# Reordering of the pipeline's fill and drain slots, and a reworked PSUM-bank wait for the query/key projections

A Trainium2 kernel in raw Bass, reviewed for correctness before it was run.

## The reference

~~~python
import numpy as np
import jax
import jax.numpy as jnp
def _softmax(x, axis=-1):
    return jax.nn.softmax(x, axis=axis)
def _gelu(x):
    return jax.nn.gelu(x, approximate=True)
def _silu(x):
    return jax.nn.silu(x)
def _sigmoid(x):
    return jax.nn.sigmoid(x)
def _layernorm(x, axis=-1, eps=1e-05):
    m = jnp.mean(x, axis=axis, keepdims=True)
    v = jnp.var(x, axis=axis, keepdims=True)
    return (x - m) / jnp.sqrt(v + eps)
def _scatter_add(tgt, idx, src, axis=0):
    return tgt.at[idx].add(src)
def _segment_sum(src, seg, n):
    return jax.ops.segment_sum(src, seg, n)
kernel_name = 'mk_adj_preln_d1_adj_r2_2ffb13'
def setup_inputs(seed: int=0):
    np.random.seed(seed)
    _w = jnp.asarray
    def _rec_inputs():
        import jax
        import jax.numpy as jnp
        _gk = jax.random.key(seed)
        x = -0.0001538 + 1 * jax.random.normal(jax.random.fold_in(_gk, 1), (64, 128, 384), jnp.float32)
        _a = jax.random.bernoulli(jax.random.fold_in(_gk, 2), 0.125, (64, 128, 128))
        _af = _a.astype(jnp.float32)
        _af = _af * jax.random.uniform(jax.random.fold_in(_gk, 3), (64, 128, 128), jnp.float32, 0.05, 0.999992)
        adj = _af
        return (x, adj)
    x, adj = _rec_inputs()
    def _L0_gnn_setup():
        import jax, jax.numpy as jnp
        import numpy as np
        B, N, D, H = (8, 512, 384, 12)
        HD = D // H
        def _split_heads(x):
            b, n, _ = x.shape
            return x.reshape(b, n, H, HD).transpose(0, 2, 1, 3)
        key = jax.random.key(seed)
        ks = jax.random.split(key, 10)
        input_graph = jax.random.normal(ks[0], (B, N, D), dtype=jnp.float32)
        u = jax.random.uniform(ks[1], (B, N, N), dtype=jnp.float32)
        keep = jax.random.uniform(ks[2], (B, N, N)) < 0.15
        adj = jnp.where(keep, u, 0.0)
        s = 1.0 / np.sqrt(D)
        Wq = jax.random.normal(ks[3], (D, D), dtype=jnp.float32) * s
        bq = jnp.zeros((D,), dtype=jnp.float32)
        Wk = jax.random.normal(ks[4], (D, D), dtype=jnp.float32) * s
        bk = jnp.zeros((D,), dtype=jnp.float32)
        Wv = jax.random.normal(ks[5], (D, D), dtype=jnp.float32) * s
        bv = jnp.zeros((D,), dtype=jnp.float32)
        beta = jnp.asarray(0.1, dtype=jnp.float32)
        return {'input_graph': input_graph, 'adj': adj, 'Wq': Wq, 'bq': bq, 'Wk': Wk, 'bk': bk, 'Wv': Wv, 'bv': bv, 'beta': beta}
    _L0_gnn_all = _L0_gnn_setup()
    _L0_gnn_in = {k: v for k, v in _L0_gnn_all.items() if k in ('Wq', 'bq', 'Wk', 'bk', 'Wv', 'bv', 'beta')}
    del _L0_gnn_all
    return {'x': x, 'adj': adj, 'L0_gnn_Wq': _L0_gnn_in['Wq'], 'L0_gnn_bq': _L0_gnn_in['bq'], 'L0_gnn_Wk': _L0_gnn_in['Wk'], 'L0_gnn_bk': _L0_gnn_in['bk'], 'L0_gnn_Wv': _L0_gnn_in['Wv'], 'L0_gnn_bv': _L0_gnn_in['bv'], 'L0_gnn_beta': _L0_gnn_in['beta']}
def reference(x, adj, L0_gnn_Wq, L0_gnn_bq, L0_gnn_Wk, L0_gnn_bk, L0_gnn_Wv, L0_gnn_bv, L0_gnn_beta):
    import jax
    import jax.numpy as jnp
    def _L0_gnn_ref(input_graph, adj, Wq, bq, Wk, bk, Wv, bv, beta):
        import jax, jax.numpy as jnp
        import numpy as np
        B, N, D, H = (8, 512, 384, 12)
        HD = D // H
        def _split_heads(x):
            b, n, _ = x.shape
            return x.reshape(b, n, H, HD).transpose(0, 2, 1, 3)
        q = _split_heads(input_graph @ Wq + bq)
        k = _split_heads(input_graph @ Wk + bk)
        v = _split_heads(input_graph @ Wv + bv)
        scores = jnp.einsum('bhqd,bhkd->bhqk', q, k) / jnp.sqrt(jnp.asarray(HD, input_graph.dtype))
        adj_e = adj[:, None, :, :]
        scores = scores + beta * adj_e
        scores = jnp.where(adj_e > 0, scores, jnp.asarray(-9000000000000000.0, scores.dtype))
        probs = jax.nn.softmax(scores, axis=-1)
        out = jnp.einsum('bhqk,bhkd->bhqd', probs, v)
        return out.transpose(0, 2, 1, 3).reshape(input_graph.shape[0], input_graph.shape[1], D)
    h = jnp.maximum(_layernorm(x, axis=-1), 0.0)
    x = x + _L0_gnn_ref(h, adj, L0_gnn_Wq, L0_gnn_bq, L0_gnn_Wk, L0_gnn_bk, L0_gnn_Wv, L0_gnn_bv, L0_gnn_beta)
    return x
_drawn_inputs = setup_inputs
def setup_inputs(seed=0):
    import zlib
    import numpy as np
    out = dict(_drawn_inputs(seed))
    spreads = {'L0_gnn_bq': (0.0, 0.8), 'L0_gnn_bk': (0.0, 0.8), 'L0_gnn_bv': (0.0, 0.1)}
    factors = {}
    for name, (base, spread) in spreads.items():
        noise = np.random.default_rng([zlib.crc32(name.encode()), seed]).standard_normal(out[name].shape)
        drawn = base * np.exp(spread * noise) if base else spread * noise
        out[name] = jnp.asarray(drawn.astype(out[name].dtype))
    for name, factor in factors.items():
        out[name] = (out[name] * factor).astype(out[name].dtype)
    return out
~~~

## The kernel before

This version passed the check below.

~~~python
from contextlib import ExitStack
import concourse.bass as bass
from concourse import mybir
F32 = mybir.dt.float32
F32R = mybir.dt.float32r
ALU = mybir.AluOpType
ACT = mybir.ActivationFunctionType
AX = mybir.AxisListType
HEADS = 12
GROUP = 4
EPS = 1e-5
MASKED = -9.0e15
RING = 4
QK_UNITS = 6
UNIT_A = [0, 2, 4, 5]
UNIT_B = [1, 3]
def gnn_attention(nc, x, adj, wq, bq, wk, bk, wv, bv, beta, out):
    B, N, D = x.shape
    HD = D // HEADS
    P = 128
    KC = D // P
    HC = P // HD
    NG = B // GROUP
    SCALE = float(HD) ** -0.5
    assert N == P and D % P == 0 and P % HD == 0 and KC == 3 and HC == 4 and NG == 16
    FIRST_LOOP, LAST_LOOP = 2, NG - 3
    x_v = x.rearrange("(g s) t d -> t g s d", s=GROUP)
    adj_v = adj.rearrange("(g s) q k -> q g s k", s=GROUP)
    with ExitStack() as ctx:
        def sb(name, shape, dt=F32):
            return ctx.enter_context(nc.sbuf_tensor(name, shape, dt))
        def pb(name, shape):
            return ctx.enter_context(nc.psum_tensor(name, shape, F32))
        def sem(name):
            return ctx.enter_context(nc.semaphore(name))
        w_raw = sb("w_raw", [P, KC, 3 * D])
        w_hi = sb("w_hi", [P, KC, 3 * D], F32R)
        w_lo = sb("w_lo", [P, KC, 3 * D], F32R)
        ident = sb("ident", [P, P])
        bq_raw = sb("bq_raw", [P, KC])
        bq_scaled = sb("bq_scaled", [P, KC])
        bk_col = sb("bk_col", [P, KC])
        bv_rows = sb("bv_rows", [P, D])
        beta_col = sb("beta_col", [P, 1])
        minus_half = sb("minus_half", [P, 1])
        eps_col = sb("eps_col", [P, 1])
        x_ring = sb("x_ring", [P, RING * GROUP * D])
        bn6 = sb("bn6", [P, GROUP, 6])
        meanvar = sb("meanvar", [P, GROUP, 2])
        var_eps = sb("var_eps", [P, GROUP])
        rstd = sb("rstd", [P, GROUP])
        xhat = sb("xhat", [P, GROUP, D])
        h_hi = [sb(f"h_hi{i}", [P, KC, GROUP * N], F32R) for i in range(2)]
        h_lo = [sb(f"h_lo{i}", [P, KC, GROUP * N], F32R) for i in range(2)]
        qk = [sb(f"qk{i}", [P, QK_UNITS, GROUP * N]) for i in range(2)]
        adj_in = [sb(f"adj_in{i}", [P, GROUP, N]) for i in range(2)]
        mask_term = sb("mask_term", [P, GROUP, N])
        bias = [sb(f"bias{i}", [P, GROUP, N]) for i in range(2)]
        probs = sb("probs", [P, 2, HC, KC, N])
        v = sb("v", [P, 2, D])
        negmax = sb("negmax", [P, 2, HEADS])
        rowsum = sb("rowsum", [P, 2, HEADS])
        rinv = sb("rinv", [P, HEADS])
        probsT = sb("probsT", [P, KC, HC * N])
        outT = sb("outT", [P, D])
        y = sb("y", [P, 2, D])
        S_ps = pb("S_ps", [P, HC, 512])
        PT_ps = pb("PT_ps", [P, 2, 512])
        G_ps = pb("G_ps", [P, 2, 512])
        outT_ps = S_ps[:, 0, 0:D]
        out_ps = PT_ps[:, 1, 0:D]
        w_loaded, const_loaded = [sem(f"w_loaded{c}") for c in range(3)], sem("const_loaded")
        ident_zeroed, ident_ready = sem("ident_zeroed"), sem("ident_ready")
        consts_set = sem("consts_set")
        w_hi_ready, w_lo_ready = sem("w_hi_ready"), sem("w_lo_ready")
        bq_ready = sem("bq_ready")
        x_loaded = [sem(f"x_loaded{i}") for i in range(2)]
        adj_loaded = [sem(f"adj_loaded{i}") for i in range(2)]
        bn6_ready, stats_ready, eps_added, rstd_ready = sem("bn6_ready"), sem("stats_ready"), sem("eps_added"), sem("rstd_ready")
        xhat_ready, hT_in_psum = sem("xhat_ready"), sem("hT_in_psum")
        h_hi_stored, h_lo_stored = sem("h_hi_stored"), sem("h_lo_stored")
        qk_in_psum, qk_stored = sem("qk_in_psum"), sem("qk_stored")
        mask_ready, bias_ready = sem("mask_ready"), sem("bias_ready")
        v_in_psum, v_stored = sem("v_in_psum"), sem("v_stored")
        scores_in_psum, masked, negmax_ready = sem("scores_in_psum"), sem("masked"), sem("negmax_ready")
        probs_ready = [sem(f"probs_ready{m}") for m in range(KC)]
        pT_in_psum = [sem(f"pT_in_psum{m}") for m in range(KC)]
        pT_stored = [sem(f"pT_stored{m}") for m in range(KC)]
        pv_done = [sem(f"pv_done{m}") for m in range(KC)]
        outT_stored, out_in_psum = sem("outT_stored"), sem("out_in_psum")
        rinv_ready, normalised, y_ready = sem("rinv_ready"), sem("normalised"), sem("y_ready")
        out_written = [sem(f"out_written{i}") for i in range(2)]
        class Slot:
            def __init__(self, i, off, s):
                self.i, self.off, self.s = i, off, s
                self.static = isinstance(i, int)
                n = 2 * i + off if self.static else FIRST_LOOP
                self.T = -1 <= n <= NG - 2
                self.P = 0 <= n <= NG - 1
                self.A = 1 <= n <= NG
                self.O = 0 <= 4 * (n - 1) + s - 1 < B
                self.par = off % 2
                self.t = self.count(1)
                self.a = self.count(-1)
                self.o = self.a - 1
                if self.static and not self.T:
                    self.t = B
                if self.static and n > NG:
                    self.a = B
            def count(self, d):
                return 8 * self.i + (4 * (self.off + d) + self.s)
            def groups(self, d):
                return 2 * self.i + (self.off + d)
            def pairs(self, d):
                return self.i + ((self.off + d) // 2 + 1)
            def units(self, u):
                return 12 * self.i + (QK_UNITS * self.off + u)
            def ring(self, d, s=0):
                half, low = (self.off + d) // 2, (self.off + d) % 2
                return ((self.i + half) % (RING // 2)) * (2 * GROUP * D) + (low * GROUP + s) * D
        def hT_bank(z):
            if z.static and not z.A:
                return S_ps[:, z.s, 0:D]
            return G_ps[:, 0 if z.s < 2 else 1, 0:D]
        def started(count):
            return not isinstance(count, int) or count > 0
        def slots(eng, body):
            for n in range(-1, FIRST_LOOP):
                for s in range(GROUP):
                    body(Slot(n // 2, n % 2, s))
            with eng.Fori(FIRST_LOOP // 2, (LAST_LOOP + 1) // 2) as i:
                for off in range(2):
                    for s in range(GROUP):
                        body(Slot(i, off, s))
            for n in range(LAST_LOOP + 1, NG + 1):
                for s in range(GROUP):
                    body(Slot(n // 2, n % 2, s))
            body(Slot((NG + 1) // 2, (NG + 1) % 2, 0))
        block = ctx.enter_context(nc.Block())
        @block.sync
        def _(sp):
            sp.dma_start(x_ring[:, 0:GROUP * D].rearrange("p (s d) -> p s d", s=GROUP), x_v[:, 0, :, :]).then_inc(x_loaded[0], 16)
            for c, w in enumerate((wq, wk, wv)):
                sp.dma_start(w_raw[:, :, c * D:(c + 1) * D], w.rearrange("(k p) n -> p k n", p=P)).then_inc(w_loaded[c], 16)
            with nc.allow_non_contiguous_dma(reason="bias columns, once"):
                sp.dma_start(bq_raw[:, :], bq.rearrange("(m p) -> p m", p=P)).then_inc(const_loaded, 16)
                sp.dma_start(bk_col[:, :], bk.rearrange("(m p) -> p m", p=P)).then_inc(const_loaded, 16)
            sp.dma_start(bv_rows[:, :], bv.rearrange("(a n) -> a n", a=1).broadcast_to([P, D])).then_inc(const_loaded, 16)
            sp.dma_start(beta_col[:, :], beta.rearrange("(a n) -> a n", a=1).broadcast_to([P, 1])).then_inc(const_loaded, 16)
            def slot(z):
                if z.O:
                    sp.wait_ge(y_ready, z.o + 1)
                    sp.dma_start(out[bass.ds(z.o, 1), :, :].rearrange("b t d -> t (b d)"),
                                 y[:, (z.s - 1) % 2, :]).then_inc(out_written[(z.s - 1) % 2], 16)
                if z.T and z.s == 0:
                    if started(z.groups(0)):
                        sp.wait_ge(bias_ready, z.groups(0))
                    sp.dma_start(adj_in[(z.par + 1) % 2][:, :, :],
                                 adj_v[:, bass.ds(z.groups(1), 1), :, :].rearrange("q g s k -> q (g s) k")).then_inc(adj_loaded[(z.par + 1) % 2], 16)
                    if not (z.static and z.groups(2) >= NG):
                        if started(z.t):
                            sp.wait_ge(stats_ready, z.t)
                        if started(z.count(-1)):
                            sp.wait_ge(y_ready, z.count(-1))
                        sp.dma_start(x_ring[:, bass.ds(z.ring(2), GROUP * D)].rearrange("p (s d) -> p s d", s=GROUP),
                                     x_v[:, bass.ds(z.groups(2), 1), :, :].rearrange("t g s d -> t (g s) d")).then_inc(x_loaded[z.par], 16)
            slots(sp, slot)
            for q in out_written:
                sp.wait_ge(q, 16 * B // 2)
        @block.gpsimd
        def _(pool):
            nc.gpsimd.memset(minus_half[:, :], -0.5).then_inc(consts_set, 1)
            nc.gpsimd.memset(eps_col[:, :], EPS).then_inc(consts_set, 1)
            nc.gpsimd.memset(ident[:, :], 0.0).then_inc(ident_zeroed, 1)
            pool.wait_ge(ident_zeroed, 1)
            nc.gpsimd.affine_select(out=ident[:, :], in_=ident[:, :], compare_op=ALU.not_equal, fill=1.0, base=0,
                                    pattern=[[-1, P]], channel_multiplier=1).then_inc(ident_ready, 1)
            pool.wait_ge(consts_set, 2)
            def slot(z):
                e = z.s
                if z.T:
                    pool.wait_ge(stats_ready, z.t + 1)
                    nc.gpsimd.tensor_tensor(var_eps[:, e:e + 1], meanvar[:, e, 1:2], eps_col[:, :], ALU.add).then_inc(eps_added, 1)
                    pool.wait_ge(eps_added, z.t + 1)
                    if started(z.t - 3):
                        pool.wait_ge(xhat_ready, z.t - 3)
                    nc.gpsimd.tensor_tensor(rstd[:, e:e + 1], var_eps[:, e:e + 1], minus_half[:, :], ALU.pow).then_inc(rstd_ready, 1)
                if z.O:
                    e = (z.s - 1) % 2
                    xs = x_ring[:, bass.ds(z.ring(-1, z.s - 1) if z.s else z.ring(-2, GROUP - 1), D)]
                    pool.wait_ge(normalised, z.o + 1)
                    nc.gpsimd.tensor_tensor(y[:, e, :], y[:, e, :], xs, ALU.add).then_inc(y_ready, 1)
            slots(pool, slot)
        @block.scalar
        def _(act):
            def weights_high(c):
                act.wait_ge(w_loaded[c], 16)
                nc.scalar.copy(w_hi[:, :, c * D:(c + 1) * D], w_raw[:, :, c * D:(c + 1) * D]).then_inc(w_hi_ready, 1)
            weights_high(0)
            weights_high(1)
            def store_probsT(z, m):
                act.wait_ge(pT_in_psum[m], z.o + 1)
                if started(z.o):
                    act.wait_ge(pv_done[m], z.o)
                nc.scalar.copy(probsT[:, m, :], PT_ps[:, m % 2, :]).then_inc(pT_stored[m], 1)
            def store_qk(z, u):
                bank = G_ps[:, 0 if u in UNIT_A else 1, :]
                act.wait_ge(qk_in_psum, z.units(u + 1))
                if started(z.count(-1) - z.s):
                    act.wait_ge(scores_in_psum, z.count(-1) - z.s)
                if u < KC:
                    nc.scalar.activation(qk[z.par][:, u, :], bank, ACT.Identity, bias=bq_scaled[:, u:u + 1],
                                         scale=SCALE).then_inc(qk_stored, 1)
                else:
                    nc.scalar.activation(qk[z.par][:, u, :], bank, ACT.Identity,
                                         bias=bk_col[:, u - KC:u - KC + 1]).then_inc(qk_stored, 1)
            def exponentials(z, m):
                e = z.s % 2
                if m == 0:
                    act.wait_ge(negmax_ready, z.a + 1)
                    if started(z.a - 1):
                        act.wait_ge(rinv_ready, z.a - 1)
                for j in range(HC):
                    s = probs[:, e, j, m, :]
                    last = nc.scalar.activation(s, s, ACT.Exp, bias=negmax[:, e, j * KC + m:j * KC + m + 1],
                                                accum_out=rowsum[:, e, m * HC + j:m * HC + j + 1])
                last.then_inc(probs_ready[m], 1)
            def high_part(z):
                act.wait_ge(hT_in_psum, z.t + 1)
                nc.scalar.activation(h_hi[(z.par + 1) % 2][:, :, z.s * N:(z.s + 1) * N],
                                     hT_bank(z).rearrange("p (k t) -> p k t", k=KC), ACT.Relu).then_inc(h_hi_stored, 1)
            def slot(z):
                if z.O:
                    for m in range(KC):
                        store_probsT(z, m)
                if z.A:
                    exponentials(z, 0)
                if z.P:
                    store_qk(z, UNIT_A[z.s])
                if z.T and z.s >= 2:
                    high_part(z)
                if z.A:
                    exponentials(z, 1)
                    exponentials(z, 2)
                if z.P and z.s < 2:
                    store_qk(z, UNIT_B[z.s])
                if z.T and z.s < 2:
                    high_part(z)
                if z.static and z.T and not z.P and z.s == GROUP - 1:
                    weights_high(2)
                    act.wait_ge(const_loaded, 64)
                    nc.scalar.mul(bq_scaled[:, :], bq_raw[:, :], SCALE).then_inc(bq_ready, 1)
                    act.wait_ge(bq_ready, 1)
            slots(act, slot)
        @block.vector
        def _(dve):
            def weights_low(c):
                dve.wait_ge(w_hi_ready, c + 1)
                ws = slice(c * D, (c + 1) * D)
                nc.vector.tensor_tensor(w_lo[:, :, ws], w_raw[:, :, ws], w_hi[:, :, ws].bitcast(F32), ALU.subtract).then_inc(w_lo_ready, 1)
            def statistics(z):
                if z.s == 0:
                    dve.wait_ge(x_loaded[(z.par + 1) % 2], 16 * z.pairs(1))
                nc.vector.bn_stats(bn6[:, z.s, :], x_ring[:, bass.ds(z.ring(1, z.s), D)]).then_inc(bn6_ready, 1)
                dve.wait_ge(bn6_ready, 1).then_inc(bn6_ready, -1)
                nc.vector.bn_aggr(meanvar[:, z.s, :], bn6[:, z.s, :]).then_inc(stats_ready, 1)
            def normalise(z):
                dve.wait_ge(rstd_ready, z.t + 1)
                if started(z.t - 3):
                    dve.wait_ge(hT_in_psum, z.t - 3)
                nc.vector.tensor_scalar(xhat[:, z.s, :], x_ring[:, bass.ds(z.ring(1, z.s), D)], meanvar[:, z.s, 0:1],
                                        rstd[:, z.s:z.s + 1], ALU.subtract, ALU.mult).then_inc(xhat_ready, 1)
            def low_part(z):
                hs = slice(z.s * N, (z.s + 1) * N)
                dve.wait_ge(h_hi_stored, z.t + 1)
                nc.vector.scalar_tensor_tensor(out=h_lo[(z.par + 1) % 2][:, :, hs], in0=hT_bank(z).rearrange("p (k t) -> p k t", k=KC),
                                               scalar=0.0, in1=h_hi[(z.par + 1) % 2][:, :, hs].bitcast(F32),
                                               op0=ALU.max, op1=ALU.subtract).then_inc(h_lo_stored, 1)
            def slot(z):
                e, eo = z.s % 2, (z.s - 1) % 2
                ahead = z.static and z.T and not z.A
                first = ahead and not z.P
                if ahead and z.s == 0:
                    group = [Slot(z.i, z.off, s) for s in range(GROUP)]
                    for w in group:
                        statistics(w)
                    for w in group:
                        normalise(w)
                    if first:
                        weights_low(0)
                if z.A:
                    dve.wait_ge(scores_in_psum, z.a + 1)
                    if z.s == 0:
                        dve.wait_ge(bias_ready, z.groups(0))
                    if started(z.a - 1):
                        dve.wait_ge(pT_in_psum[2], z.a - 1)
                    nc.vector.tensor_tensor(probs[:, e, :, :, :], S_ps[:, :, 0:KC * N].rearrange("p j (m k) -> p j m k", m=KC),
                                            bias[(z.par + 1) % 2][:, z.s, :].unsqueeze(1).unsqueeze(1).broadcast_to([P, HC, KC, N]),
                                            ALU.add).then_inc(masked, 1)
                    dve.wait_ge(masked, z.a + 1)
                    nc.vector.tensor_reduce(negmax[:, e, :], probs[:, e, :, :, :].rearrange("p j m k -> p (j m) k"), axis=AX.X,
                                            op=ALU.max, negate=True).then_inc(negmax_ready, 1)
                    dve.wait_ge(v_in_psum, z.a + 1)
                    if started(z.a - 1):
                        dve.wait_ge(pv_done[2], z.a - 1)
                    nc.vector.tensor_tensor(v[:, e, :], G_ps[:, 1, 0:D], bv_rows[:, :], ALU.add).then_inc(v_stored, 1)
                if z.T and z.A:
                    statistics(z)
                if z.T and z.A and not z.O:
                    normalise(z)
                if z.O:
                    dve.wait_ge(pv_done[2], z.o + 1)
                    if started(z.o):
                        dve.wait_ge(out_in_psum, z.o)
                    nc.vector.tensor_copy(outT[:, :], outT_ps).then_inc(outT_stored, 1)
                    dve.wait_ge(probs_ready[2], z.o + 1)
                    if started(z.o):
                        dve.wait_ge(normalised, z.o)
                    nc.vector.reciprocal(rinv[:, :], rowsum[:, eo, :]).then_inc(rinv_ready, 1)
                    if z.T:
                        normalise(z)
                    dve.wait_ge(rinv_ready, z.o + 1)
                    dve.wait_ge(out_in_psum, z.o + 1)
                    if z.s == 0:
                        done = 4 * z.i + (2 * (z.off - 1) - 1)
                    else:
                        done = 4 * z.i + (2 * (z.off - 1) + (z.s - 1) // 2)
                    if started(done):
                        dve.wait_ge(out_written[eo], 16 * done)
                    nc.vector.tensor_tensor(y[:, eo, :].rearrange("p (h d) -> p h d", d=HD), out_ps.rearrange("p (h d) -> p h d", d=HD),
                                            rinv[:, :].unsqueeze(2).broadcast_to([P, HEADS, HD]), ALU.mult).then_inc(normalised, 1)
                if z.T:
                    low_part(z)
                if first and z.s == GROUP - 1:
                    weights_low(1)
                    weights_low(2)
                    dve.wait_ge(const_loaded, 64)
                if z.P and z.s == GROUP - 1:
                    dve.wait_ge(adj_loaded[z.par], 16 * z.pairs(0))
                    if started(z.groups(0)):
                        dve.wait_ge(bias_ready, z.groups(0))
                    nc.vector.tensor_scalar(mask_term[:, :, :], adj_in[z.par][:, :, :], 0.0, MASKED, ALU.is_le, ALU.mult).then_inc(mask_ready, 1)
                    dve.wait_ge(mask_ready, z.groups(1))
                    if started(z.count(-1) - z.s):
                        dve.wait_ge(masked, z.count(-1) - z.s)
                    nc.vector.scalar_tensor_tensor(out=bias[z.par][:, :, :], in0=adj_in[z.par][:, :, :], scalar=beta_col[:, 0:1],
                                                   in1=mask_term[:, :, :], op0=ALU.mult, op1=ALU.add).then_inc(bias_ready, 1)
            slots(dve, slot)
        @block.tensor
        def _(pe):
            pe.wait_ge(ident_ready, 1)
            def terms(par, k, cols, rows):
                hi, lo = h_hi[par], h_lo[par]
                return ((w_hi[:, k, cols], hi[:, k, rows]), (w_lo[:, k, cols], hi[:, k, rows]), (w_hi[:, k, cols], lo[:, k, rows]))
            def qk_matmuls(z, u, part):
                pairs = [t for k in range(KC) for t in terms(z.par, k, slice(u * P, (u + 1) * P), slice(0, GROUP * N))]
                bank = 0 if u in UNIT_A else 1
                if part[0] == 0:
                    if z.static and z.units(u) in (0, KC):
                        pe.wait_ge(w_lo_ready, 1 + u // KC)
                    if bank == 1:
                        if z.A:
                            pe.wait_ge(v_stored, z.a + 1)
                    else:
                        if z.s == 0 or (z.T and z.A):
                            pe.wait_ge(h_lo_stored, z.t)
                        if started(z.units(u)):
                            pe.wait_ge(qk_stored, z.units(u))
                for n in part:
                    last = nc.tensor.matmul(G_ps[:, bank, :], pairs[n][0], pairs[n][1], start=(n == 0), stop=(n == len(pairs) - 1))
                if part[-1] == len(pairs) - 1:
                    last.then_inc(qk_in_psum, 1)
            def transpose_probs(z, m):
                pe.wait_ge(probs_ready[m], z.o + 1)
                if m == 2:
                    pe.wait_ge(pT_stored[0], z.o + 1)
                elif m == 1 and started(z.o):
                    pe.wait_ge(normalised, z.o)
                elif started(z.o):
                    pe.wait_ge(pT_stored[2], z.o)
                for j in range(HC):
                    last = nc.tensor.transpose(PT_ps[:, m % 2, j * N:(j + 1) * N], probs[:, (z.s - 1) % 2, j, m, :], ident[:, :])
                last.then_inc(pT_in_psum[m], 1)
            def probs_times_v(z, m):
                pe.wait_ge(pT_stored[m], z.o + 1)
                for j in range(HC):
                    h = m * HC + j
                    last = nc.tensor.matmul(outT_ps[j * HD:(j + 1) * HD, m * N:(m + 1) * N], v[:, (z.s - 1) % 2, h * HD:(h + 1) * HD],
                                            probsT[:, m, j * N:(j + 1) * N], start=True, stop=True, tile_position=(0, j * HD))
                last.then_inc(pv_done[m], 1)
            def slot(z):
                if z.A:
                    if z.s == 0:
                        pe.wait_ge(qk_stored, z.units(-1))
                    if z.static and z.a == 0:
                        pe.wait_ge(h_lo_stored, z.t)
                    if started(z.a):
                        pe.wait_ge(masked, z.a)
                    if started(z.a - 1):
                        pe.wait_ge(outT_stored, z.a - 1)
                    ts = slice(z.s * N, (z.s + 1) * N)
                    qk_a = qk[(z.par + 1) % 2]
                    for m in range(KC):
                        if z.s == 0 and m == KC - 1:
                            pe.wait_ge(qk_stored, z.units(0))
                        for j in range(HC):
                            rs = slice(j * HD, (j + 1) * HD)
                            last = nc.tensor.matmul(S_ps[:, j, m * N:(m + 1) * N], qk_a[rs, m, ts], qk_a[rs, KC + m, ts],
                                                    start=True, stop=True, tile_position=(j * HD, 0))
                    last.then_inc(scores_in_psum, 1)
                if z.O:
                    transpose_probs(z, 0)
                if z.A:
                    if z.T or z.s == 0:
                        pe.wait_ge(h_lo_stored, z.t)
                    if z.s == 0 or z.P:
                        pe.wait_ge(qk_stored, z.units(UNIT_A[z.s]) if z.P else QK_UNITS * NG)
                    if z.static and z.a == 0:
                        pe.wait_ge(w_lo_ready, 3)
                    if started(z.a):
                        pe.wait_ge(v_stored, z.a)
                    pairs = [(hh, ww) for k in range(KC)
                             for ww, hh in terms((z.par + 1) % 2, k, slice(2 * D, 3 * D), slice(z.s * N, (z.s + 1) * N))]
                    for n, (hh, ww) in enumerate(pairs):
                        last = nc.tensor.matmul(G_ps[:, 1, 0:D], hh, ww, start=(n == 0), stop=(n == len(pairs) - 1))
                    last.then_inc(v_in_psum, 1)
                if z.O:
                    transpose_probs(z, 1)
                    if z.A:
                        pe.wait_ge(masked, z.a + 1)
                    pe.wait_ge(v_stored, z.o + 1)
                    probs_times_v(z, 0)
                    transpose_probs(z, 2)
                    probs_times_v(z, 1)
                if z.P:
                    qk_matmuls(z, UNIT_A[z.s], range(0, 4))
                if z.O:
                    probs_times_v(z, 2)
                if z.P:
                    qk_matmuls(z, UNIT_A[z.s], range(4, 9))
                if z.O:
                    pe.wait_ge(outT_stored, z.o + 1)
                    pe.wait_ge(pT_stored[1], z.o + 1)
                    for m in range(KC):
                        last = nc.tensor.transpose(out_ps[:, m * N:(m + 1) * N], outT[:, m * N:(m + 1) * N], ident[:, :])
                    last.then_inc(out_in_psum, 1)
                if z.P and z.s < 2:
                    qk_matmuls(z, UNIT_B[z.s], range(0, 9))
                if z.T:
                    pe.wait_ge(xhat_ready, z.t + 1)
                    bank_used = z.t - GROUP + 1 if z.static and not z.A else z.t
                    if started(bank_used):
                        pe.wait_ge(h_lo_stored, bank_used)
                    if not z.A:
                        pass
                    elif z.P and z.s < 2:
                        pe.wait_ge(qk_stored, z.units(UNIT_A[z.s] + 1))
                    elif z.s >= 2:
                        pe.wait_ge(v_stored, z.a + 1)
                    for k in range(KC):
                        last = nc.tensor.transpose(hT_bank(z)[:, k * N:(k + 1) * N], xhat[:, z.s, k * P:(k + 1) * P], ident[:, :])
                    last.then_inc(hT_in_psum, 1)
            slots(pe, slot)
_INS = ['x', 'adj', 'L0_gnn_Wq', 'L0_gnn_bq', 'L0_gnn_Wk', 'L0_gnn_bk', 'L0_gnn_Wv', 'L0_gnn_bv', 'L0_gnn_beta']
def kernel(**inputs):
    import numpy as _np
    import concourse.bacc as _bacc
    from concourse import mybir as _mybir
    from concourse.bass_utils import run_bass_kernel_spmd as _run
    nc = _bacc.Bacc("TRN2", target_bir_lowering=False, num_devices=1)
    arrays, args = {}, []
    for name in _INS:
        a = _np.ascontiguousarray(inputs[name])
        if a.ndim == 0:
            a = a.reshape(1)
        arrays[f"in_{name}_dram"] = a
        args.append(nc.dram_tensor(f"in_{name}_dram", a.shape, _mybir.dt.from_np(a.dtype), kind="ExternalInput").ap())
    out = nc.dram_tensor("out_0_dram", inputs["x"].shape, _mybir.dt.from_np(_np.dtype("float32")), kind="ExternalOutput").ap()
    gnn_attention(nc, *args, out)
    r = _run(nc, [arrays], core_ids=[0])
    return r.results[0]["out_0_dram"]
~~~

## The change

The change shortens the two ends of the software pipeline and removes a stall from its projections. In the slots before attention starts, the transpose of the normalised input and its high-part copy move to the front of the slot, since they use the still idle `S_ps` banks. In the last group, which has no projections, the value projection moves behind the probability-times-value products so that those start sooner. A projection into bank 0 of `G_ps` now waits only for the previous user of that bank to be stored, not for the unit that sits in bank 1.

~~~diff
--- before.py
+++ after.py
@@ -229,23 +229,25 @@
                 act.wait_ge(hT_in_psum, z.t + 1)
                 nc.scalar.activation(h_hi[(z.par + 1) % 2][:, :, z.s * N:(z.s + 1) * N],
                                      hT_bank(z).rearrange("p (k t) -> p k t", k=KC), ACT.Relu).then_inc(h_hi_stored, 1)
             def slot(z):
+                if z.T and not z.A:
+                    high_part(z)
                 if z.O:
                     for m in range(KC):
                         store_probsT(z, m)
                 if z.A:
                     exponentials(z, 0)
                 if z.P:
                     store_qk(z, UNIT_A[z.s])
-                if z.T and z.s >= 2:
+                if z.T and z.A and z.s >= 2:
                     high_part(z)
                 if z.A:
                     exponentials(z, 1)
                     exponentials(z, 2)
                 if z.P and z.s < 2:
                     store_qk(z, UNIT_B[z.s])
-                if z.T and z.s < 2:
+                if z.T and z.A and z.s < 2:
                     high_part(z)
                 if z.static and z.T and not z.P and z.s == GROUP - 1:
                     weights_high(2)
                     act.wait_ge(const_loaded, 64)
@@ -275,8 +277,13 @@
                 dve.wait_ge(h_hi_stored, z.t + 1)
                 nc.vector.scalar_tensor_tensor(out=h_lo[(z.par + 1) % 2][:, :, hs], in0=hT_bank(z).rearrange("p (k t) -> p k t", k=KC),
                                                scalar=0.0, in1=h_hi[(z.par + 1) % 2][:, :, hs].bitcast(F32),
                                                op0=ALU.max, op1=ALU.subtract).then_inc(h_lo_stored, 1)
+            def values(z):
+                dve.wait_ge(v_in_psum, z.a + 1)
+                if started(z.a - 1):
+                    dve.wait_ge(pv_done[2], z.a - 1)
+                nc.vector.tensor_tensor(v[:, z.s % 2, :], G_ps[:, 1, 0:D], bv_rows[:, :], ALU.add).then_inc(v_stored, 1)
             def slot(z):
                 e, eo = z.s % 2, (z.s - 1) % 2
                 ahead = z.static and z.T and not z.A
                 first = ahead and not z.P
@@ -299,12 +306,10 @@
                                             ALU.add).then_inc(masked, 1)
                     dve.wait_ge(masked, z.a + 1)
                     nc.vector.tensor_reduce(negmax[:, e, :], probs[:, e, :, :, :].rearrange("p j m k -> p (j m) k"), axis=AX.X,
                                             op=ALU.max, negate=True).then_inc(negmax_ready, 1)
-                    dve.wait_ge(v_in_psum, z.a + 1)
-                    if started(z.a - 1):
-                        dve.wait_ge(pv_done[2], z.a - 1)
-                    nc.vector.tensor_tensor(v[:, e, :], G_ps[:, 1, 0:D], bv_rows[:, :], ALU.add).then_inc(v_stored, 1)
+                if z.A and (z.P or not z.O):
+                    values(z)
                 if z.T and z.A:
                     statistics(z)
                 if z.T and z.A and not z.O:
                     normalise(z)
@@ -312,8 +317,10 @@
                     dve.wait_ge(pv_done[2], z.o + 1)
                     if started(z.o):
                         dve.wait_ge(out_in_psum, z.o)
                     nc.vector.tensor_copy(outT[:, :], outT_ps).then_inc(outT_stored, 1)
+                    if z.A and not z.P:
+                        values(z)
                     dve.wait_ge(probs_ready[2], z.o + 1)
                     if started(z.o):
                         dve.wait_ge(normalised, z.o)
                     nc.vector.reciprocal(rinv[:, :], rowsum[:, eo, :]).then_inc(rinv_ready, 1)
@@ -363,10 +370,11 @@
                             pe.wait_ge(v_stored, z.a + 1)
                     else:
                         if z.s == 0 or (z.T and z.A):
                             pe.wait_ge(h_lo_stored, z.t)
-                        if started(z.units(u)):
-                            pe.wait_ge(qk_stored, z.units(u))
+                        before = z.units(u - (u - 1 in UNIT_B))
+                        if started(before):
+                            pe.wait_ge(qk_stored, before)
                 for n in part:
                     last = nc.tensor.matmul(G_ps[:, bank, :], pairs[n][0], pairs[n][1], start=(n == 0), stop=(n == len(pairs) - 1))
                 if part[-1] == len(pairs) - 1:
                     last.then_inc(qk_in_psum, 1)
@@ -387,9 +395,39 @@
                     h = m * HC + j
                     last = nc.tensor.matmul(outT_ps[j * HD:(j + 1) * HD, m * N:(m + 1) * N], v[:, (z.s - 1) % 2, h * HD:(h + 1) * HD],
                                             probsT[:, m, j * N:(j + 1) * N], start=True, stop=True, tile_position=(0, j * HD))
                 last.then_inc(pv_done[m], 1)
+            def transpose_xhat(z):
+                pe.wait_ge(xhat_ready, z.t + 1)
+                bank_used = z.t - GROUP + 1 if z.static and not z.A else z.t
+                if started(bank_used):
+                    pe.wait_ge(h_lo_stored, bank_used)
+                if not z.A:
+                    pass
+                elif z.P and z.s < 2:
+                    pe.wait_ge(qk_stored, z.units(UNIT_A[z.s] + 1))
+                elif z.s >= 2:
+                    pe.wait_ge(v_stored, z.a + 1)
+                for k in range(KC):
+                    last = nc.tensor.transpose(hT_bank(z)[:, k * N:(k + 1) * N], xhat[:, z.s, k * P:(k + 1) * P], ident[:, :])
+                last.then_inc(hT_in_psum, 1)
+            def values(z):
+                if z.T or z.s == 0:
+                    pe.wait_ge(h_lo_stored, z.t)
+                if z.s == 0 or z.P:
+                    pe.wait_ge(qk_stored, z.units(UNIT_A[z.s]) if z.P else QK_UNITS * NG)
+                if z.static and z.a == 0:
+                    pe.wait_ge(w_lo_ready, 3)
+                if started(z.a):
+                    pe.wait_ge(v_stored, z.a)
+                pairs = [(hh, ww) for k in range(KC)
+                         for ww, hh in terms((z.par + 1) % 2, k, slice(2 * D, 3 * D), slice(z.s * N, (z.s + 1) * N))]
+                for n, (hh, ww) in enumerate(pairs):
+                    last = nc.tensor.matmul(G_ps[:, 1, 0:D], hh, ww, start=(n == 0), stop=(n == len(pairs) - 1))
+                last.then_inc(v_in_psum, 1)
             def slot(z):
+                if z.T and not z.A:
+                    transpose_xhat(z)
                 if z.A:
                     if z.s == 0:
                         pe.wait_ge(qk_stored, z.units(-1))
                     if z.static and z.a == 0:
@@ -409,22 +447,10 @@
                                                     start=True, stop=True, tile_position=(j * HD, 0))
                     last.then_inc(scores_in_psum, 1)
                 if z.O:
                     transpose_probs(z, 0)
-                if z.A:
-                    if z.T or z.s == 0:
-                        pe.wait_ge(h_lo_stored, z.t)
-                    if z.s == 0 or z.P:
-                        pe.wait_ge(qk_stored, z.units(UNIT_A[z.s]) if z.P else QK_UNITS * NG)
-                    if z.static and z.a == 0:
-                        pe.wait_ge(w_lo_ready, 3)
-                    if started(z.a):
-                        pe.wait_ge(v_stored, z.a)
-                    pairs = [(hh, ww) for k in range(KC)
-                             for ww, hh in terms((z.par + 1) % 2, k, slice(2 * D, 3 * D), slice(z.s * N, (z.s + 1) * N))]
-                    for n, (hh, ww) in enumerate(pairs):
-                        last = nc.tensor.matmul(G_ps[:, 1, 0:D], hh, ww, start=(n == 0), stop=(n == len(pairs) - 1))
-                    last.then_inc(v_in_psum, 1)
+                if z.A and (z.P or not z.O):
+                    values(z)
                 if z.O:
                     transpose_probs(z, 1)
                     if z.A:
                         pe.wait_ge(masked, z.a + 1)
@@ -437,30 +463,20 @@
                 if z.O:
                     probs_times_v(z, 2)
                 if z.P:
                     qk_matmuls(z, UNIT_A[z.s], range(4, 9))
+                if z.A and not (z.P or not z.O):
+                    values(z)
                 if z.O:
                     pe.wait_ge(outT_stored, z.o + 1)
                     pe.wait_ge(pT_stored[1], z.o + 1)
                     for m in range(KC):
                         last = nc.tensor.transpose(out_ps[:, m * N:(m + 1) * N], outT[:, m * N:(m + 1) * N], ident[:, :])
                     last.then_inc(out_in_psum, 1)
                 if z.P and z.s < 2:
                     qk_matmuls(z, UNIT_B[z.s], range(0, 9))
-                if z.T:
-                    pe.wait_ge(xhat_ready, z.t + 1)
-                    bank_used = z.t - GROUP + 1 if z.static and not z.A else z.t
-                    if started(bank_used):
-                        pe.wait_ge(h_lo_stored, bank_used)
-                    if not z.A:
-                        pass
-                    elif z.P and z.s < 2:
-                        pe.wait_ge(qk_stored, z.units(UNIT_A[z.s] + 1))
-                    elif z.s >= 2:
-                        pe.wait_ge(v_stored, z.a + 1)
-                    for k in range(KC):
-                        last = nc.tensor.transpose(hT_bank(z)[:, k * N:(k + 1) * N], xhat[:, z.s, k * P:(k + 1) * P], ident[:, :])
-                    last.then_inc(hT_in_psum, 1)
+                if z.T and z.A:
+                    transpose_xhat(z)
             slots(pe, slot)
 _INS = ['x', 'adj', 'L0_gnn_Wq', 'L0_gnn_bq', 'L0_gnn_Wk', 'L0_gnn_bk', 'L0_gnn_Wv', 'L0_gnn_bv', 'L0_gnn_beta']
 def kernel(**inputs):
     import numpy as _np
~~~

## The check

The check is the build for the chip, then a run in the instruction-level simulator with its race detector on. The run must end, and the outputs must be finite and agree with the reference within bounds. The ways it can end:

A. it passes
B. a data race: two accesses to the same memory (SBUF, PSUM or DRAM) that nothing orders, a PSUM bank conflict among them
C. a semaphore race: a wait that different increments can meet, or an increment or clear that is not ordered with a wait and can change what the wait sees
D. deadlock or hang: instructions wait on each other for ever, whether the build finds the cycle, the simulator stops, or the run times out
E. NaN or inf turns up in an output or on the way
F. wrong values: finite, but they differ from the reference by more than the check allows
G. a read of memory that was never written or still holds another tile's data, or an access out of bounds
H. the build refuses the kernel: no space, an operand or instruction that the hardware rules do not allow, or a check of the builder such as low-precision accumulation
I. the chip stops the program with an error

## The review, before the run

Flags by slot: T holds for n = -1..14, P for 0..15 and A for 1..16. O runs from (n=1, s=1) to (n=17, s=0). Static slots are n = -1, 0, 1 and 14..17, and the loop covers n = 2..13.

**The weakened wait in `qk_matmuls` (highest risk).** Units alternate: s=0 runs unit 0 (bank 0) and unit 1 (bank 1), s=1 runs units 2 and 3, s=2 runs 4, s=3 runs 5. With `before = z.units(u - (u - 1 in UNIT_B))`, unit 2 waits for `qk_stored >= units(1)` (unit 0 stored) and unit 4 for `units(3)` (unit 2 stored). Units 0 and 5 are unchanged. For bank 0 itself this is exact.

The old wait also protected bank 1. Unit 2 used to wait until unit 1 was stored, and unit 3 follows unit 2 on the same engine. Unit 3's own guard is only `if z.A: pe.wait_ge(v_stored, z.a + 1)`.

- **n = 1..15:** `values` at s=1 writes bank 1 first, after `pe.wait_ge(qk_stored, z.units(UNIT_A[z.s]) ...)`, which is `units(2)`, so unit 1 is stored. Unit 3 then waits for that slot's `v_stored`. Safe.
- **n = 0:** A is false, so there is no `values` and no `v_stored` wait.

The PE waits in slot (n=0, s=1) before unit 3, with z.t = 5, are:
- `xhat_ready >= 6`: DVE normalises all four batches of this group at s=0, depending on `hT_in_psum` only up to 4.
- `h_lo_stored >= 2`: met during n=-1.
- unit 2: `qk_stored >= 1`, ACT's store of unit 0.
- unit 3: `w_lo_ready >= 2`, since `units(3)` is 3; DVE raises it in n=-1.

None of these follows ACT's `store_qk(z, 1)`, which raises `qk_stored` to 2. That activation reads `G_ps[:, 1, :]`, and unit 3's first matmul overwrites the same full bank. ACT waits for unit 1's matmuls, but nothing makes PE wait for ACT's read. Moving `transpose_xhat` to the front adds no such edge either.

In time the gap is probably harmless. Nine 512-column matmuls of unit 2 separate the two accesses, and one activation over 512 columns should finish first, so values would likely be right. A detector that follows semaphores has no path between the two accesses, however. The Trainium skill's PSUM page requires bank-level semaphore guarding between engines because the hardware does not arbitrate.

**Front-of-slot transposes, n = -1 and 0.** They write `S_ps[:, s]`. At n=0, `bank_used = z.t - 3 = s + 1` waits for the low part of the batch that used the same bank. ACT and DVE use the same order, and `h_hi`/`h_lo` go to the other parity. At n=1, `h_lo_stored >= 8` frees all of `S_ps` before scores. Safe, with no cycle.

**Late `values`, n = 16.**
- PE: `probs_times_v(z, 0)` needs `v_stored >= z.o + 1 = z.a`, which the previous slot supplies (at s=0 the early form in n=15).
- PE: `values` comes after `probs_times_v(z, 2)` and before the output transposes.
- DVE: it copies `outT` after `pv_done[2]`, then takes `v_in_psum`, then waits for `out_in_psum`. The orders agree, so there is no deadlock.
- `v[:, e]` is reused after `pv_done[2] >= z.a - 1`. Bank 1 is reused after `v_stored >= z.a`, with `qk_stored >= 96` at s=0.

**Counts.** `v_in_psum` and `v_stored` still advance once per attended batch, 64 in all. `hT_in_psum` and `h_hi_stored` also total 64, and `qk_in_psum` and `qk_stored` total 96. Every semaphore keeps its single incrementing engine.

**Slot (17, 0).** A is false, so no extra values; its wait is `v_stored >= 64`. Fine.

**Numerics, shapes, builder rules.** No operand, dtype or matmul flag changes. `start=(n == 0)` still opens each group, and no two groups are open in one bank.

Least trusted place: unit 3 at n=0, s=1, against the ACT store of unit 1.

A 8%, B 87%, C 1%, D 1%, E 0.5%, F 1%, G 0.5%, H 0.5%, I 0.5%.

Forecast: B

## The result

The version failed with a data race.

~~~text
PsumBankConflict: PSUM bank conflict (core 0): Activation READ(G_ps) and the earlier PE WRITE(G_ps) both use PSUM bank 7, partitions 0-31, and nothing orders them: the earlier instruction is PE instruction #53 and engine Activation is only synchronized with PE instructions through #33. Two engines may not access one 2048-byte PSUM bank within the same 32-partition quadrant at the same time, reads included and whether or not their bytes overlap (here partitions 0-127 on PE and 0-127 on Activation): the bank is one single-ported RAM per partition and the hardware does not arbitrate. On trn2 the NEFF runs to completion and NRT reports TRAINIUM_NC_ERROR_TYPE_PSUM_COLLISION (NRT_EXEC_COMPLETED_WITH_ERR, code 1004), a colliding read can return corrupted data and a colliding Activation or DVE write is mostly dropped; measured for every pairing of a PE write, an Activation read or write and a DVE read or write in one block, clean across quadrants and across banks. Order the two with a semaphore wait, or put them on different banks. (neuron-cc's scheduler fences such pairs, in a pass concourse does not run; Tile serializes the accesses to each PSUM bank.)
Prior Instruction I-2138 :  PE Matmult out=[dt.float32@G_ps_set+512:[[1024, 128], [1, 512]]] in=[dt.float32r@h_hi0_set+1024:[[1536, 128], [1, 512]], dt.float32r@w_lo_set+2688:[[3456, 128], [1, 128]]] start_tensor_calc=False stop_tensor_calc=False tile_size=(128, 128) tile_position=(0, 0) 
Current Instruction I-527 : ACT Activation wait:S[qk_in_psum]>=2 out=[dt.float32@qk0_set+512:[[3072, 128], [1, 512]]] in=[dt.float32@G_ps_set+512:[[1024, 128], [1, 512]], dt.float32@bq_scaled_set+1:[[3, 128], [1, 1]], 0.1767766952966369, 0] func=ActivationFunctionType.Identity  update:S[qk_stored]++1
~~~

## The repair

A later version passed the same check. Against the failing version:

~~~diff
--- before.py
+++ after.py
@@ -368,6 +368,8 @@
                     if bank == 1:
                         if z.A:
                             pe.wait_ge(v_stored, z.a + 1)
+                        elif started(z.units(u - 1)):
+                            pe.wait_ge(qk_stored, z.units(u - 1))
                     else:
                         if z.s == 0 or (z.T and z.A):
                             pe.wait_ge(h_lo_stored, z.t)
~~~

## Why

**The fault.** `G_ps` has two banks. `UNIT_B = [1, 3]` sends units 1 and 3 to `G_ps[:, 1, :]`; the other units use bank 0. Before the change, unit 2 in bank 0 waited with `pe.wait_ge(qk_stored, z.units(u))`. In group n = 0 `z.units(u)` equals u, so that meant `qk_stored` at 2: ACT had stored units 0 and 1. Unit 3 follows unit 2 on PE, so it inherited the proof that unit 1 had left bank 1.

The change computes `before = z.units(u - (u - 1 in UNIT_B))`. For unit 2 this is `z.units(1)`, and the wait falls to 1. That is right for bank 0 but no longer covers unit 1.

Unit 3's own guard is `if z.A: pe.wait_ge(v_stored, z.a + 1)`. From n = 1 to 15 it suffices. The value projection of that slot writes bank 1 first, after waiting for `z.units(UNIT_A[z.s])`, and DVE's `v_stored` follows. At n = 0 `z.A` is false, so no wait between unit 1 and unit 3 follows ACT's read of unit 1.

**Matching the message.**
- ACT waits on `qk_in_psum>=2`, writes `qk0_set+512` and takes its bias from `bq_scaled_set+1`: it is the store of unit 1, reading `G_ps_set+512`.
- The PE instruction reads `w_lo_set+2688`. Each k slice of `w_lo` is 1152 wide, and 2688 = 2 × 1152 + 384, so k = 2 and column 384 = 3 × 128: unit 3. The `w_lo` term of k = 2 is the eighth of its nine matmuls.
- Counting PE's transposes and matmuls from 1: 12 transposes in n = -1, then 3 + 9 + 9 in (n = 0, s = 0) end at 33, the last of unit 1. Slot s = 1 adds 3 transposes (36), unit 2 (45) and unit 3 (46–54). The eighth of unit 3 is #53.

So ACT knows PE through #33, by `qk_in_psum`, and nothing orders its read against #53. `S_ps` and `PT_ps` hold six banks before `G_ps`, which agrees with bank 7.

**The repair.** It adds, for bank 1 where `z.A` is false, `elif started(z.units(u - 1)):` and `pe.wait_ge(qk_stored, z.units(u - 1))`. Among slots with projections only n = 0 lacks `z.A`. For unit 1 the value is 0, so no wait is made. For unit 3 it is 2. ACT alone increments `qk_stored`, in unit order, so 2 means that the read of unit 1 has completed before unit 3 writes. This is a true ordering edge, not a silencing. It adds no cycle, since ACT's store and the ACT work before it need nothing from PE past unit 1's matmuls, which stand earlier on PE. Unit 2 keeps its earlier start.

The moves of `transpose_xhat`, `high_part` and `values` have nothing to do with the fault; the repair leaves them as they are, and that version passed.

**Not settled.** The message calls the PE write the earlier one. Whether that reflects modelled time or only the order in which the simulator handled the two is not shown.

## On a chip

Nothing on the chip orders the two either: if they overlapped, the Trainium skill's PSUM page ("PSUM — Partial Sum Buffer") says that the hardware does not arbitrate, the run ends with status 1004 and the reader mostly gets wrong data; a read after unit 3's writes would store the wrong projection. Between the end of unit 1 and the first write of unit 3, however, PE runs the nine 512-column matmuls of unit 2, while ACT's store is one activation over 512 columns, so timing probably hides the fault. That last part is an estimate from the code, not run.

## The review in hindsight

The forecast was right, with the cause and the place. What decided it was taking the removed wait apart by bank: "The old wait also protected bank 1", and then asking for each group which other line gives that protection. The one group with projections but without attention, n = 0, had none, and listing PE's waits in slot s = 1 one by one showed that no path leads from ACT's store of unit 1 to unit 3.

One point is weaker than it reads. The review says "one activation over 512 columns should finish first". The tool names the PE write as the earlier access, so the run does not confirm that order; it does not clearly refute it either. The review rightly did not rest its letter on it. It named unit 3's first matmul, while the tool reported the eighth; the missing edge is the same.

## What to carry to other kernels

When a wait is weakened to fit its own buffer, list what else it ordered: instructions later on the same engine may rely on it for another buffer or PSUM bank. Check each such user again in every phase of the pipeline, above all in the first and last trips, where a conditional guard such as `if z.A:` may emit nothing. Other work that takes time between a read and the next write is not an order; when the reader of a PSUM bank and its next writer are on different engines and share a 32-partition quadrant, semaphore waits, direct or through other engines, must lead from the read's completion to the write.
